# A change to a kernel

A Trainium2 kernel in raw Bass. Each change is traced through the code before it is run; then its result is given, and at the end why.

## The inputs

From the reference program:

~~~python
kernel_name = 'mk_decoder_postln_d1_seqx_r8_bbb4d6'
~~~

The reference program's inputs, by name, type and shape:

~~~text
x: float32 [16, 128, 128]
ctx_1024: float32 [16, 128, 128]
L0_attn_ln_gamma: float32 [128]
L0_attn_ln_beta: float32 [128]
L0_attn_w_qkv: float32 [128, 3072]
L0_attn_w_out: float32 [1024, 128]
L0_attn_b_out: float32 [128]
L0_ffn_gate_w: float32 [128, 8]
L0_ffn_gate_b: float32 [8]
L0_ffn_w1: float32 [8, 128, 512]
L0_ffn_b1: float32 [8, 512]
L0_ffn_w2: float32 [8, 512, 128]
L0_ffn_b2: float32 [8, 128]
L0_ffn_ln_g: float32 [128]
L0_ffn_ln_b: float32 [128]
~~~

## The kernel

This version passes the check below. Parts that the changes do not touch are left out, as marked.

~~~python
import math
from contextlib import ExitStack
import concourse.bass as bass
from concourse import mybir
F32 = mybir.dt.float32
F32R = mybir.dt.float32r
U32 = mybir.dt.uint32
I32 = mybir.dt.int32
ALU = mybir.AluOpType
ACT = mybir.ActivationFunctionType
AX = mybir.AxisListType
B, N, D = 16, 128, 128
H, HD = 16, 64
PAIRS = H // 2
QUADS = H // 4
E, F = 8, 512
FT = F // 128
CHUNK = 512
EPS = 1e-5
INV_TEMP = 1.0 / 0.9
CROSS_SCALE = float(D) ** -0.5
CHUNKS = [0, 2 * CHUNK, CHUNK, 3 * CHUNK, 4 * CHUNK, 5 * CHUNK]
ROPE_CHUNKS = 4
COS, SIN = 0, 1
SLOTS = 128
GROUPS = [(0, 10), (10, B)]
ROUTED = [(0, 5), (5, 8), (8, 10), (10, 13), (13, B)]
GROUP_OF = [0, 0, 0, 1, 1]
LAST_PART = [2, 4]
TOKENS = [N * (n1 - n0) for n0, n1 in GROUPS]
TILES = [(2 * T - E) // SLOTS + E for T in TOKENS]
FIRST = [0, TILES[0]]
ALL_TILES = sum(TILES)
STRIDE = [2048, 1024]
ROWS = [E * S for S in STRIDE]
TAKEN = ALL_TILES * SLOTS
W = D + E
FULL = [T // SLOTS for T in TOKENS]
SCATTERED = [32 * (n1 - n0) for n0, n1 in ROUTED]
RING, LEAD = 8, 4
W_RING = 6
Y_RING = 6
WIDE = 2
SETS = [(n, n + WIDE) for n in range(0, B, WIDE)]
FIRST_SETS = GROUPS[0][1] // WIDE
Z_RING = 3
PAD = 8
def head_of(t, j):
    return 4 * (t // 2) + j, t % 2
def made(count, most):
    return min(count, most)
class Turn:
    def __init__(self, b):
        self.b = b
    def has(self, k):
        return 0 <= self.b + k < B
    def ring(self, k):
        return (self.b + k) % 2
def turns(iteration):
    for b in range(-3, B + 3):
        iteration(Turn(b))
def after(eng, sem, count):
    if count > 0:
        eng.wait_ge(sem, count)
def decoder_kernel(nc, x, ctx_kv, w_qkv, w_out, b_out, gate_w, gate_b,
                   w1, w2, b2, ffn_g, ffn_b, rope, masks, route, ctx_t, vecs, out):
    with ExitStack() as stack:
        def sb(name, shape, dt=F32):
            return stack.enter_context(nc.sbuf_tensor(name, shape, dt))
        def sem(name):
            return stack.enter_context(nc.semaphore(name))
        x_slots = [nc.dram_tensor(f"x_slots_{g}", (ROWS[g], W), F32, kind="Internal").ap() for g in range(2)]
        y_tokens = nc.dram_tensor("y_tokens", (TAKEN + 2 * B * N, D), F32, kind="Internal").ap()
        ps = stack.enter_context(nc.psum_tensor("ps", [128, 8, 512], F32))
# ... lines 75 to 89 left out
        earlier = sb("earlier", [128, 128])
# ... lines 91 to 99 left out
        taken_row = routes[:, 162 + B:162 + B + ALL_TILES]
        ropes = sb("ropes", [128, 2, 2, HD])
        vec_cols = sb("vec_cols", [128, 2 + E * FT])
        gamma, beta = vec_cols[:, 0:1], vec_cols[:, 1:2]
# ... lines 104 to 112 left out
        table = sb("table", [128, 1])
        zeros = sb("zeros", [128, max(FULL) * W])
        wqkv_hi = sb("wqkv_hi", [128, 6, CHUNK], F32R)
        wqkv_lo = sb("wqkv_lo", [128, 6, CHUNK], F32R)
# ... lines 117 to 128 left out
        rot = sb("rot", [128, 2, CHUNK])
        qT = sb("qT", [128, 2, 2, PAIRS, N])
        kT = sb("kT", [128, 2, PAIRS, N])
        v_sb = sb("v_sb", [128, 2, H * HD])
        probs = sb("probs", [128, QUADS, 4, N])
        negmax = sb("negmax", [128, QUADS, 4])
# ... lines 135 to 194 left out
            def moments(self, dve, tiles, at=0, made=None):
                k = len(tiles)
                self.tiles_done += k
                for t, tile in enumerate(tiles):
                    if made is not None:
                        dve.wait_ge(s_mixed_pe, made + t + 1)
                    dve.bn_stats(self.stats[:, at + t, :], tile).then_inc(self.s_stats, 1)
                dve.wait_ge(self.s_stats, self.tiles_done)
                dve.memset(hold[:, :], 0.0)
                for t in range(k):
                    dve.bn_aggr(self.mv[:, at + t, :], self.stats[:, at + t, :]).then_inc(self.s_mv, 1)
                dve.wait_ge(self.s_mv, self.tiles_done)
                dve.tensor_scalar(self.veps[:, at:at + k], self.mv[:, at:at + k, 1], EPS, None,
                                  ALU.add).then_inc(self.s_veps, 1)
            def root(self, pool, n, k=1, at=0):
                pool.wait_ge(self.s_veps, n)
                pool.tensor_tensor(self.rstd[:, at:at + k], self.veps[:, at:at + k], half[:, :].to_broadcast([128, k]),
                                   ALU.pow).then_inc(self.s_rstd, 1)
            def deviation(self, act, n, k, at):
                act.wait_ge(self.s_veps, n)
                act.activation(self.veps[:, at:at + k], self.veps[:, at:at + k], ACT.Sqrt).then_inc(self.s_dev, 1)
            def invert(self, dve, n, k, at):
                dve.wait_ge(self.s_dev, n)
                dve.reciprocal(self.rstd[:, at:at + k], self.veps[:, at:at + k]).then_inc(self.s_rstd, 1)
        norm_x, norm_1, norm_2 = Norm("norm_x"), Norm("norm_1"), Norm("norm_2")
        norm_f, norm_3 = Norm("norm_f", Z_RING * WIDE), Norm("norm_3", Z_RING * WIDE)
        s_x = [sem("x_first_loaded"), sem("x_rest_loaded")]
        s_ident = sem("ident_loaded")
        s_rope = sem("rope_tables_loaded")
        s_bout = sem("b_out_loaded")
        s_const = sem("other_consts_loaded")
        s_wqkv = [sem(f"wqkv_chunk_{c}_loaded") for c in range(6)]
        s_ctx = [sem("ctx_even_loaded"), sem("ctx_odd_loaded")]
        s_w2 = sem("w2_loaded")
        s_cleared = [sem("x_slots_0_cleared"), sem("x_slots_1_cleared")]
        s_turned = sem("three_transposed")
        s_x2T = sem("x2_transposed")
        s_proj = sem("proj_made")
        s_rotT = sem("rot_transposed")
        s_scores = sem("scores_made")
        s_probsT = sem("probs_transposed")
        s_pv = sem("pv_made")
        s_attn = sem("attn_out_made")
        s_dots = sem("cross_dots_made")
        s_cprobsT = sem("cross_probs_transposed")
        s_cross = sem("cross_out_made")
        s_vec = sem("vec_cols_loaded")
        s_half = sem("half_set")
        s_blank = sem("other_heads_blanked")
        s_zeros = sem("zeros_set")
        s_wqkv_lo = [sem("wqkv_lo_made_by_VectorE"), sem("wqkv_lo_made_by_GpSimd")]
        s_xc = sem("xc_made")
        s_roped = sem("rope_products_made")
        s_negmax = sem("negmax_made")
        s_rden = sem("rden_made")
        s_heads = sem("heads_copied")
        s_y1 = sem("y1_made")
        s_x1 = sem("x1_made")
        s_cdots = sem("cross_dots_masked")
        s_cmax = sem("cross_max_made")
        s_cneg = sem("cross_negmax_made")
        s_crden = sem("cross_rden_made")
        s_y2 = sem("y2_made")
        s_x2 = sem("x2_made")
        s_wqkv_hi = sem("wqkv_hi_made")
        s_xn = sem("xn_made")
        s_rotT_sb = sem("rotT_copied")
        s_v = sem("v_copied")
        s_exp = sem("exp_made")
        s_probsT_sb = sem("probsT_copied")
        s_x1T_sb = sem("x1T_copied")
        s_cexp = sem("cross_exp_made")
        s_cprobsT_sb = sem("cross_probsT_copied")
        s_x2T_sb = sem("x2T_copied")
        s_rot = sem("rot_made")
        s_probs = sem("probs_normalised")
        s_biased = sem("x_biased")
        s_xn_lo = sem("xn_lo_made")
        s_logits = sem("logits_made")
# ... lines 274 to 310 left out
        def bcast(v):
            return v.rearrange("(a n) -> a n", a=1).to_broadcast([128, v.shape[0]])
        def group_of(u):
            g = 0 if u < TILES[0] else 1
            return g, u - FIRST[g]
        @block.sync
        def _(sp):
# ... lines 318 to 332 left out
            def clear(g, lo, per):
                dst = x_slots[g][lo:lo + 128 * per].rearrange("(p r) d -> p (r d)", p=128)
                sp.dma_start(dst, zeros[:, 0:per * W]).then_inc(s_cleared[g], 16)
            def clear_group(g, experts):
                for e in experts:
                    clear(g, e * STRIDE[g], FULL[g])
            def load_ctx(n):
                after(sp, s_cross, n - 1)
                sp.dma_start(ctx_in[:, n % 2, :], ctx_kv[n]).then_inc(s_ctx[n % 2], 16)
                sp.dma_start(ctxT_in[:, n % 2, :], ctx_t[n]).then_inc(s_ctx[n % 2], 16)
            def iteration(t):
                b = t.b
                if b == -1:
                    sp.wait_ge(s_zeros, 1)
                    clear_group(0, range(0, 4))
                if b == 0:
# ... lines 349 to 374 left out
            def scattered(tiles):
                for n in range(Y_RING):
                    sp.wait_ge(s_y_out[n], 16 * len(range(n, tiles, Y_RING)))
            def pair(k):
                n0, n1 = SETS[k]
                src = y_tokens[TAKEN + 2 * N * n0:TAKEN + 2 * N * n1].rearrange("(n p j) d -> p n (j d)", p=N, j=2)
                sp.dma_start(y_pair[:, n0:n1, :, :].rearrange("p n j d -> p n (j d)"), src).then_inc(s_paired[k], 16)
            def late_pair(n):
                src = y_tokens[TAKEN + 2 * N * n:TAKEN + 2 * N * (n + 1)].rearrange("(p j) d -> p (j d)", p=N)
                sp.dma_start(y_pair[:, n, :, :].rearrange("p j d -> p (j d)"), src).then_inc(s_paired_late[n - GROUPS[1][0]], 16)
# ... lines 385 to 399 left out
            for u in range(LEAD, ALL_TILES):
# ... lines 401 to 406 left out
                if u >= W_RING and u != FIRST[1]:
                    load_w1(u)
                if u == PAIRS_AT[0]:
                    scattered(TILES[0])
                if u in PAIRS_AT:
                    pair(PAIRS_AT.index(u))
            for k in range(FIRST_SETS - 1):
                store(k)
# ... lines 415 to 421 left out
        def _(act):
            act.dma_start(vec_cols[:, :], vecs).then_inc(s_vec, 16)
            act.dma_start(ident[:, :], masks[0]).then_inc(s_ident, 16)
            def wqkv_high(c):
                act.wait_ge(s_wqkv[c], 16)
                act.activation(wqkv_hi[:, c, :], wqkv_in[c], ACT.Copy).then_inc(s_wqkv_hi, 1)
            wqkv_high(0)
            act.wait_ge(s_vec, 16)
            def turned_copy(u):
                act.wait_ge(s_xt, u + 1)
                act.activation(xT[:, u % 3, :], xt_ps, ACT.Copy).then_inc(s_xt_sb, 1)
# ... lines 433 to 439 left out
            def begin():
                turned_copy(0)
                turned_copy(1)
            def begin_gelu():
                act.wait_ge(s_tiles, 1)
                e = act.value_load(expert_of[0][0:1, 0:1]).with_bounds(min_val=0, max_val=E - 1)
                gelu(0, 0, e)
                gelu(0, 1, e)
            def tile(u):
                if u + 1 < ALL_TILES:
                    g, t = group_of(u + 1)
                    if u + 1 == FIRST[1]:
                        act.wait_ge(s_tiles, 2)
                    e = act.value_load(expert_of[g][0:1, t:t + 1]).with_bounds(min_val=0, max_val=E - 1)
                if u + 2 < ALL_TILES:
                    turned_copy(u + 2)
                if u + 1 < ALL_TILES:
                    gelu(u + 1, 0, e)
                    gelu(u + 1, 1, e)
            def drain(b, slot):
                if (b, slot) == BEGIN:
                    begin()
                if (b, slot) == (B, 1):
                    begin_gelu()
                for u in EARLY.get((b, slot), []):
                    tile(u)
            def exps(b, t):
# ... lines 467 to 472 left out
            def probsT_copy(b, t):
                act.wait_ge(s_probsT, 4 * b + t + 1)
                after(act, s_pv, 2 * b + t // 2)
                act.activation(probsT[:, t % 2, :, :].rearrange("p a b -> p (a b)"), probsT_ps,
                               ACT.Copy).then_inc(s_probsT_sb, 1)
            def heads_copy(b, r, o):
                act.wait_ge(s_pv, 2 * b + o + 1)
                act.activation(headsT[:, r, 4 * o:4 * o + 4, :].rearrange("p a b -> p (a b)"), pv_ps,
                               ACT.Copy).then_inc(s_heads, 1)
            def rotT_copy(b, r, c):
# ... lines 483 to 487 left out
                else:
                    act.activation(qT[0:HD, r, 0, four, :], turned[0:HD], ACT.Copy)
                    act.activation(qT[HD:128, r, 1, four, :], turned[HD:128], ACT.Copy).then_inc(s_rotT_sb, 1)
            def iteration(t):
                b = t.b
# ... lines 493 to 559 left out
                ins.then_inc(s_gated, 1)
            def last_norm(k):
                n0, n1 = SETS[k]
                at = k % Z_RING * WIDE
                act.wait_ge(s_shift_3, k - FIRST_SETS + 1)
                for i in range(WIDE):
                    ins = act.activation(res[:, n0 + i, :], z2[:, k % Z_RING, i, :], ACT.Identity,
                                         bias=shift_3[:, at + i:at + i + 1], scale=norm_3.rstd[:, at + i:at + i + 1])
                ins.then_inc(s_res_act, 1)
            for u in range(EARLY_TILES, ALL_TILES):
                tile(u)
                if DIAGONALS_FROM <= u < DIAGONALS_FROM + B - GROUPS[1][0]:
                    n = GROUPS[1][0] + u - DIAGONALS_FROM
                    act.wait_ge(s_gsteps[1], 3)
                    act.wait_ge(s_probsT, 4 * B)
                    act.activation(diag[:, n - GROUPS[1][0], 0, :], ident[:, :], ACT.Copy,
                                   scale=pair_g[:, 2, n:n + 1]).then_inc(s_diag[0], 1)
                for k in MIX_AT:
                    if u == MIX_AT[k]:
                        gate_first(k)
            gate_first(FIRST_SETS - 1)
            act.activation(table[:, :], euler[:, :], ACT.Sqrt)
            for k in range(FIRST_SETS, len(SETS)):
                norm_f.deviation(act, k + 1, WIDE, k % Z_RING * WIDE)
            for k in range(FIRST_SETS, len(SETS)):
                norm_3.deviation(act, k + 1, WIDE, k % Z_RING * WIDE)
                if FIRST_SETS < k:
                    last_norm(k - 1)
        @block.gpsimd
        def _(pool):
            pool.memset(qT[HD:128, :, 0, :, :], 0.0).then_inc(s_blank, 1)
            pool.wait_ge(s_blank, 2)
            pool.wait_ge(s_half, 1)
            def wqkv_low(c):
                pool.wait_ge(s_wqkv_hi, c + 1)
                pool.tensor_tensor(wqkv_lo[:, c, :], wqkv_in[c], wqkv_hi[:, c, :],
                                   ALU.subtract).then_inc(s_wqkv_lo[1], 1)
            def gate_exp(g):
                pool.wait_ge(s_diff, g + 1)
                n0, n1 = GROUPS[g]
                pool.tensor_tensor(pair_g[:, 1, n0:n1], euler[:, :].to_broadcast([128, n1 - n0]), pair_g[:, 0, n0:n1],
                                   ALU.pow).then_inc(s_gexp, 1)
            def scatter(c, n, j):
                g = GROUP_OF[c]
                pool.wait_ge(s_rows, c + 1)
                pool.wait_ge(s_cleared[g], CLEARED)
                pool.indirect_dma_start(out=x_slots[g], out_offset=bass.IndirectOffsetOnAxis(ap=rows[:, j, n:n + 1], axis=0),
                                        in_=x_all[:, n, :], in_offset=None).then_inc(s_scattered[c], 16)
            def rotate(b, c):
                pool.wait_ge(s_roped, 4 * b + c + 1)
                after(pool, s_rotT, 4 * b + c - 1)
                o = rot[:, c % 2, :].rearrange("p (h s j) -> p h s j", s=2, j=HD // 2)
                co = rope_cos[:, c % 2, :].rearrange("p (h s j) -> p h s j", s=2, j=HD // 2)
                si = rope_sin[:, c % 2, :].rearrange("p (h s j) -> p h s j", s=2, j=HD // 2)
                pool.tensor_tensor(o, co, si[:, :, ::-1, :], ALU.add).then_inc(s_rot, 1)
            def normalise(b, t):
                pool.wait_ge(s_rden, 4 * b + t + 1)
                pool.tensor_tensor(probs[:, t, :, :], probs[:, t, :, :],
                                   rden[:, t, :].unsqueeze(2).to_broadcast([128, 4, N]),
                                   ALU.mult).then_inc(s_probs, 1)
            def shift(c):
                n0, n1 = ROUTED[c]
# ... lines 622 to 624 left out
            def send(u):
                n = u % Y_RING
                pool.wait_ge(s_y, u + 1)
                pool.indirect_dma_start(out=y_tokens, out_offset=bass.IndirectOffsetOnAxis(ap=y_to[:, n, :], axis=0),
                                        in_=y_out[:, n, :], in_offset=None).then_inc(s_y_out[n], 16)
            def drain(b, slot):
                for c, n, j in SCATTER_AT.get((b, slot), []):
                    scatter(c, n, j)
                if (b, slot) == (B, 0):
                    for c in range(3):
                        shift(c)
                if (b, slot) == (B, 2):
                    gate_exp(0)
                for u in EARLY.get((b, slot), []):
                    send(u)
            def iteration(t):
                b = t.b
                if t.has(-1):
                    normalise(b - 1, 3)
                if t.has(-3):
                    norm_2.root(pool, b - 2)
                if t.has(1):
                    rotate(b + 1, 0)
                if t.has(0):
                    normalise(b, 0)
                drain(b, 0)
                if t.has(1):
                    rotate(b + 1, 1)
                if b == -1:
                    wqkv_low(5)
                if t.has(0):
                    normalise(b, 1)
                if t.has(2):
                    pool.wait_ge(s_xn, 2 * (b + 3))
                    pool.tensor_tensor(xn_lo[:, t.ring(2), :], xn_f[:, t.ring(2), :], xn_hi[:, t.ring(2), :],
                                       ALU.subtract).then_inc(s_xn_lo, 1)
                drain(b, 1)
                if t.has(3):
                    norm_x.root(pool, b + 4)
                if b == -3:
                    pool.memset(zeros[:, :], 0.0).then_inc(s_zeros, 1)
                if b == -2:
                    wqkv_low(2)
                if t.has(1):
                    rotate(b + 1, 2)
                if t.has(-1):
                    norm_1.root(pool, b)
                if t.has(0):
                    normalise(b, 2)
                drain(b, 2)
                if t.has(1):
                    rotate(b + 1, 3)
                if t.has(2):
                    if b == -2:
                        pool.wait_ge(s_bout, 16)
                    pool.wait_ge(s_xc, b + 3)
                    pool.tensor_tensor(x_all[:, b + 2, 0:D], x_all[:, b + 2, 0:D], bout_bc[:, :], ALU.add).then_inc(s_biased, 1)
                drain(b, 3)
            turns(iteration)
            for u in range(EARLY_TILES, ALL_TILES):
                send(u)
                if LATE + 2 <= u < LATE + 2 + B - ROUTED[4][0]:
                    n = ROUTED[4][0] + u - LATE - 2
                    scatter(4, n, 0)
                    scatter(4, n, 1)
                if u == LATE + 6:
                    gate_exp(1)
                if DIAGONALS_FROM <= u < DIAGONALS_FROM + B - GROUPS[1][0]:
                    n = GROUPS[1][0] + u - DIAGONALS_FROM
                    pool.wait_ge(s_gsteps[1], 3)
                    pool.wait_ge(s_probsT, 4 * B)
                    pool.tensor_scalar(diag[:, n - GROUPS[1][0], 1, :], ident[:, :], pair_g[:, 3, n:n + 1], None,
                                       ALU.mult).then_inc(s_diag[1], 1)
                if u == SHIFT_AT:
                    shift(3)
                if u == SHIFT_AT + 2:
                    shift(4)
                for k in MIX_AT:
                    if u == MIX_AT[k] + 1:
                        norm_f.root(pool, k + 1, WIDE, k % Z_RING * WIDE)
                    if u == MIX_AT[k] + 2:
                        norm_3.root(pool, k + 1, WIDE, k % Z_RING * WIDE)
            k = FIRST_SETS - 1
            norm_f.root(pool, k + 1, WIDE, k % Z_RING * WIDE)
            norm_3.root(pool, k + 1, WIDE, k % Z_RING * WIDE)
        @block.vector
        def _(dve):
            dve.memset(euler[:, :], math.exp(INV_TEMP))
            dve.memset(half[:, :], -0.5).then_inc(s_half, 1)
            dve.memset(qT[0:HD, :, 1, :, :], 0.0).then_inc(s_blank, 1)
            def rope_products(b, c):
                dve.wait_ge(s_proj, 6 * b + c + 1)
                after(dve, s_rot, 4 * b + c - 1)
                p = proj_ps[c % 2].rearrange("p (h j) -> p h j", j=HD)
                for kind, dst in ((COS, rope_cos), (SIN, rope_sin)):
                    table = ropes[:, c % 2, kind, :].unsqueeze(1).to_broadcast([128, CHUNK // HD, HD])
                    ins = dve.tensor_tensor(dst[:, c % 2, :].rearrange("p (h j) -> p h j", j=HD), p, table, ALU.mult)
                ins.then_inc(s_roped, 1)
            def row_max(b, t):
                dve.wait_ge(s_scores, 4 * b + t + 1)
                dve.tensor_reduce(negmax[:, t, :], score_ps[t % 2].rearrange("p (h k) -> p h k", h=4), AX.X,
                                  ALU.max, negate=True).then_inc(s_negmax, 1)
            def recip(b, t):
                dve.wait_ge(s_exp, 4 * b + t + 1)
                dve.reciprocal(rden[:, t, :], den[:, t, :]).then_inc(s_rden, 1)
            def heads_copy(b, r, o):
                dve.wait_ge(s_pv, 2 * b + o + 1)
                dve.tensor_copy(headsT[:, r, 4 * o:4 * o + 4, :].rearrange("p a b -> p (a b)"),
                                pv_ps).then_inc(s_heads, 1)
            def normed(norm, n, dst, src):
                dve.wait_ge(norm.s_rstd, n)
                return dve.tensor_scalar(dst, src, norm.mv[:, 0, 0:1], norm.rstd[:, 0:1], ALU.subtract, ALU.mult)
            def logits_copy(n):
                dve.wait_ge(s_logits, n + 1)
                dve.tensor_tensor(logits[:, n, :], logits_ps, gateb_bc[:, :], ALU.add).then_inc(s_logits_sb, 1)
            def find_largest(n):
                dve.wait_ge(s_logits_sb, n + 1)
                dve.max(top[:, n, :], logits[:, n, :]).then_inc(s_top, 1)
            def find_experts(n):
                dve.wait_ge(s_top, n + 1)
                dve.max_index(top_at[:, n, :], top[:, n, :], logits[:, n, :]).then_inc(s_where, 1)
            def mark_experts(c):
                n0, n1 = ROUTED[c]
                full = [128, 2, n1 - n0, E]
                dve.wait_ge(s_where, n1)
                dve.tensor_tensor(hot[:, :, n0:n1, :], iota8.unsqueeze(1).unsqueeze(1).to_broadcast(full),
                                  top_at[:, n0:n1, 0:2].rearrange("p n j -> p j n").unsqueeze(3).to_broadcast(full),
                                  ALU.is_equal).then_inc(s_choice, 1)
            def add_marks(c):
                n0, n1 = ROUTED[c]
                k = n1 - n0
                at, count, steps = SUMS[c]
                dve.wait_ge(s_choice, CHOICE[c] + 1)
                dve.tensor_tensor(x_all[:, n0:n1, D:W], hot[:, 1, n0:n1, :],
                                  token_row[:, n0:n1].unsqueeze(2).to_broadcast([128, k, E]), ALU.add)
                if at > PAD:
                    dve.wait_ge(s_choice, CHOICE[c - 1] + 2 + SUMS[c - 1][2])
                    dve.tensor_copy(sums[0][:, PAD, :], carried[:, :])
                dve.tensor_tensor(sums[0][:, at:at + k, :], hot[:, 0, n0:n1, :], hot[:, 1, n0:n1, :],
                                  ALU.add).then_inc(s_choice, 1)
            def sum_step(c, step):
                at, count, steps = SUMS[c]
                src, dst = sums[step % 2], sums[(step + 1) % 2]
                lo, hi, back = PAD, PAD + count, 1 << step
                dve.wait_ge(s_choice, CHOICE[c] + 2 + step)
                ins = dve.tensor_tensor(dst[:, lo:hi, :], src[:, lo:hi, :], src[:, lo - back:hi - back, :], ALU.add)
                ins.then_inc(s_choice if step < steps - 1 else s_summed, 1)
            def carry_sum(c):
                at, count, steps = SUMS[c]
                dve.wait_ge(s_summed, c + 1)
                dve.tensor_copy(carried[:, :], sums[steps % 2][:, PAD + count - 1, :]).then_inc(s_choice, 1)
            def take_ranks(c):
                n0, n1 = ROUTED[c]
                k = n1 - n0
                dve.wait_ge(s_rank, c + 1)
                if COUNTED[c]:
                    dve.tensor_copy(counts[:, :], count_ps[0:1, :]).then_inc(s_tsteps[GROUP_OF[c]], 1)
                dve.tensor_tensor(row_e[:, 0:k, :], rank_ps[:, 0:k * E].rearrange("p (n e) -> p n e", e=E),
                                  first_row[GROUP_OF[c]].unsqueeze(1).to_broadcast([128, k, E]), ALU.add).then_inc(s_rsteps, 1)
            def pick_rows(c):
                n0, n1 = ROUTED[c]
                k = n1 - n0
                dve.wait_ge(s_rsteps, 3 * c + 1)
                dve.tensor_tensor(row_p[:, :, 0:k, :], hot[:, :, n0:n1, :],
                                  row_e[:, 0:k, :].unsqueeze(1).to_broadcast([128, 2, k, E]), ALU.mult).then_inc(s_rsteps, 1)
            def make_rows(c):
                n0, n1 = ROUTED[c]
                dve.wait_ge(s_rsteps, 3 * c + 2)
                dve.tensor_reduce(row_f[:, :, 0:n1 - n0], row_p[:, :, 0:n1 - n0, :], AX.X, ALU.add).then_inc(s_rsteps, 1)
                dve.wait_ge(s_rsteps, 3 * c + 3)
                dve.tensor_copy(rows[:, :, n0:n1], row_f[:, :, 0:n1 - n0]).then_inc(s_rows, 1)
            def count_tiles(g):
                K = FULL[g]
                dve.wait_ge(s_tsteps[g], 1)
                dve.tensor_tensor(filled[:, :, 0:K], counts[:, :].unsqueeze(2).to_broadcast([1, E, K]),
                                  fills[:, 0:K].unsqueeze(1).to_broadcast([1, E, K]), ALU.is_gt).then_inc(s_tsteps[g], 1)
                dve.wait_ge(s_tsteps[g], 2)
                dve.tensor_reduce(tiles_of[:, :], filled[:, :, 0:K], AX.X, ALU.add).then_inc(s_tsteps[g], 1)
                dve.wait_ge(s_tsteps[g], 3)
                dve.tensor_tensor(ends_p[:, :, :], upto, tiles_of[:, :].unsqueeze(1).to_broadcast([1, E, E]),
                                  ALU.mult).then_inc(s_tsteps[g], 1)
                dve.wait_ge(s_tsteps[g], 4)
                dve.tensor_reduce(ends[:, :], ends_p[:, :, :], AX.X, ALU.add).then_inc(s_tsteps[g], 1)
            def place_tiles(g):
                T = TILES[g]
                dve.wait_ge(s_tsteps[g], 5)
                dve.tensor_tensor(past[:, 0:T, :], tile_no[:, 0:T].unsqueeze(2).to_broadcast([1, T, E]),
                                  ends[:, :].unsqueeze(1).to_broadcast([1, T, E]), ALU.is_ge).then_inc(s_tsteps[g], 1)
                dve.wait_ge(s_tsteps[g], 6)
                dve.tensor_reduce(tile_e[:, 0:T], past[:, 0:T, :], AX.X, ALU.add)
                dve.tensor_tensor(past_p[:, 0:T, :], past[:, 0:T, :], tiles_of[:, :].unsqueeze(1).to_broadcast([1, T, E]),
                                  ALU.mult).then_inc(s_tsteps[g], 1)
                dve.wait_ge(s_tsteps[g], 7)
                dve.tensor_reduce(tile_s[:, 0:T], past_p[:, 0:T, :], AX.X, ALU.add).then_inc(s_tsteps[g], 1)
                dve.tensor_scalar(expert_of[g][:, :], tile_e[:, 0:T], float(E - 1), None, ALU.min)
            def list_tiles(g):
                T = TILES[g]
                dve.wait_ge(s_tsteps[g], 8)
                dve.scalar_tensor_tensor(tile_r[:, 0:T], tile_s[:, 0:T], -float(SLOTS), tile_row[:, 0:T], ALU.mult,
                                         ALU.add).then_inc(s_tsteps[g], 1)
                dve.wait_ge(s_tsteps[g], 9)
                dve.scalar_tensor_tensor(tile_s[:, 0:T], tile_e[:, 0:T], float(STRIDE[g]), tile_r[:, 0:T], ALU.mult,
                                         ALU.add).then_inc(s_tsteps[g], 1)
                dve.wait_ge(s_tsteps[g], 10)
                dve.tensor_scalar(row_of[g][:, :], tile_s[:, 0:T], float(ROWS[g] - SLOTS), None, ALU.min).then_inc(s_tiles, 1)
            def gate_difference(g):
                n0, n1 = GROUPS[g]
                dve.wait_ge(s_top, n1)
                dve.tensor_tensor(pair_g[:, 0, n0:n1], top[:, n0:n1, 1], top[:, n0:n1, 0], ALU.subtract).then_inc(s_diff, 1)
            def gate_pair(g):
                n0, n1 = GROUPS[g]
                dve.wait_ge(s_gexp, g + 1)
                d, e, g0, g1 = (pair_g[:, j, n0:n1] for j in range(4))
                dve.tensor_scalar(d, e, 1.0, None, ALU.add).then_inc(s_gsteps[g], 1)
                dve.wait_ge(s_gsteps[g], 1)
                dve.reciprocal(g0, d).then_inc(s_gsteps[g], 1)
                dve.wait_ge(s_gsteps[g], 2)
                dve.tensor_tensor(g1, e, g0, ALU.mult).then_inc(s_gsteps[g], 1)
            def tile(u):
                g, t = group_of(u)
                n = u % Y_RING
                if t == 0:
                    dve.wait_ge(s_tiles, g + 1)
                e = dve.value_load(expert_of[g][0:1, t:t + 1]).with_bounds(min_val=0, max_val=E - 1)
                dve.wait_ge(s_oe, u + 1)
                after(dve, s_y_out[n], 16 * (u // Y_RING))
                dve.tensor_tensor(y_to[:, n, :], x_in[:, u % RING, bass.ds(e + D, 1)], taken_row[:, u:u + 1], ALU.max)
                dve.tensor_tensor(y_out[:, n, :], oe_ps[u % 2], b2_bc[:, bass.ds(e * D, D)], ALU.add).then_inc(s_y, 1)
            def drain(b, slot):
                for c, first in enumerate(CHOSEN):
                    if (b, slot) == (first, 2):
                        mark_experts(c)
                    if (b, slot) == (first, 3):
                        add_marks(c)
                        sum_step(c, 0)
                    if (b, slot) == (first + 1, 0):
                        for step in range(1, SUMS[c][2]):
                            sum_step(c, step)
                    if (b, slot) == (first + 1, 2):
                        if not COUNTED[c]:
                            carry_sum(c)
                        take_ranks(c)
                    if (b, slot) == (first + 1, 3):
                        pick_rows(c)
                        if c == LAST_PART[0]:
                            count_tiles(0)
                        make_rows(c)
                if (b, slot) == (15, 0):
                    place_tiles(0)
                if (b, slot) == (15, 1):
                    list_tiles(0)
                if (b, slot) == (B, 1):
                    gate_difference(0)
                if (b, slot) == (B + 1, 0):
                    gate_pair(0)
                for u in EARLY.get((b, slot), []):
                    tile(u)
            def wqkv_low(c):
                dve.wait_ge(s_wqkv_hi, c + 1)
                dve.tensor_tensor(wqkv_lo[:, c, :], wqkv_in[c], wqkv_hi[:, c, :],
                                  ALU.subtract).then_inc(s_wqkv_lo[0], 1)
            def iteration(t):
                b = t.b
                if t.has(0):
                    row_max(b, 0)
                if t.has(-1) and b < ACT_HEADS:
                    heads_copy(b - 1, t.ring(-1), 0)
                if t.has(-3):
                    dve.wait_ge(s_cross, b - 2)
                    dve.wait_ge(s_crden, b - 2)
                    dve.scalar_tensor_tensor(y2[:, :], small_ps, cden[:, 1:2], x1[:, t.ring(-3), :], ALU.mult,
                                             ALU.add).then_inc(s_y2, 1)
                    dve.wait_ge(s_y2, b - 2)
                    norm_2.moments(dve, [y2[:, :]])
                if t.has(1):
                    rope_products(b + 1, 0)
                if b == -1:
                    wqkv_low(3)
                if t.has(0):
                    recip(b, 0)
                drain(b, 0)
                if t.has(0):
                    row_max(b, 1)
                if t.has(-3):
                    normed(norm_2, b - 2, x_all[:, b - 3, 0:D], y2[:, :]).then_inc(s_x2, 1)
                if t.has(-4):
                    find_largest(b - 4)
                if t.has(1):
                    rope_products(b + 1, 1)
                if t.has(0):
                    recip(b, 1)
                drain(b, 1)
                if t.has(0):
                    row_max(b, 2)
                if t.has(-1) and b < ACT_HEADS:
                    heads_copy(b - 1, t.ring(-1), 1)
                if t.has(-2):
                    dve.wait_ge(s_dots, b - 1)
                    dve.tensor_tensor(cdots[:, :], small_ps, cmask[:, :], ALU.add).then_inc(s_cdots, 1)
                    dve.wait_ge(s_cdots, b - 1)
                    dve.tensor_reduce(cneg[:, 0:1], cdots[:, :], AX.X, ALU.max, negate=True).then_inc(s_cmax, 1)
                    dve.wait_ge(s_cmax, b - 1)
                    dve.tensor_scalar(cneg[:, 1:2], cneg[:, 0:1], CROSS_SCALE, None, ALU.mult).then_inc(s_cneg, 1)
                if t.has(-4):
                    find_experts(b - 4)
                if t.has(1):
                    rope_products(b + 1, 2)
                if t.has(3):
                    dve.wait_ge(s_x[0 if b + 3 < 2 else 1], 16)
                    norm_x.moments(dve, [x_all[:, b + 3, 0:D]])
                if b == -2:
                    wqkv_low(1)
                if t.has(0):
                    recip(b, 2)
                if t.has(1):
                    rope_products(b + 1, 3)
                if b == -1:
                    wqkv_low(4)
                if t.has(-1):
                    dve.wait_ge(s_attn, b)
                    dve.wait_ge(s_biased, b)
                    dve.tensor_tensor(y1[:, :], small_ps, x_all[:, b - 1, 0:D], ALU.add).then_inc(s_y1, 1)
                    dve.wait_ge(s_y1, b)
                    norm_1.moments(dve, [y1[:, :]])
                drain(b, 2)
                if t.has(0):
                    row_max(b, 3)
                if t.has(3):
                    after(dve, s_turned, b + 2)
                    normed(norm_x, b + 4, xc[:, t.ring(3), :], x_all[:, b + 3, 0:D]).then_inc(s_xc, 1)
                if t.has(-1):
                    normed(norm_1, b, x1[:, t.ring(-1), :], y1[:, :]).then_inc(s_x1, 1)
                if t.has(-2):
                    dve.wait_ge(s_cexp, b - 1)
                    dve.reciprocal(cden[:, 1:2], cden[:, 0:1]).then_inc(s_crden, 1)
                if t.has(0):
                    recip(b, 3)
                if t.has(-3):
                    logits_copy(b - 3)
                drain(b, 3)
                if b == -3:
                    dve.memset(ones[:, :], 1.0)
                    for buf in sums:
                        dve.memset(buf[:, 0:PAD, :], 0.0)
                    wqkv_low(0)
                if b == -2:
                    dve.wait_ge(s_rope, 16)
                if b == 0:
# ... lines 973 to 986 left out
                else:
                    mixed = [mix_ps[n - GROUPS[1][0]] for n in range(*SETS[k])]
                norm_f.moments(dve, mixed, at, None if k < FIRST_SETS else SETS[k][0] - GROUPS[1][0])
                for i in range(WIDE):
                    ins = dve.scalar_tensor_tensor(z1[:, k % Z_RING, i, :], mixed[i], norm_f.mv[:, at + i, 0:1],
                                                   ffng_bc[:, :], ALU.subtract, ALU.mult)
                ins.then_inc(s_z, 1)
            def add_residual(k):
                n0, n1 = SETS[k]
                at = k % Z_RING * WIDE
                dve.wait_ge(norm_f.s_rstd, k + 1)
                dve.wait_ge(s_shifted, 3 if k < FIRST_SETS else len(ROUTED))
                dve.wait_ge(s_z, k + 1)
                for i in range(WIDE):
                    ins = dve.scalar_tensor_tensor(z2[:, k % Z_RING, i, :], z1[:, k % Z_RING, i, :],
                                                   norm_f.rstd[:, at + i:at + i + 1], x_all[:, n0 + i, 0:D], ALU.mult, ALU.add)
                ins.then_inc(s_y3, 1)
                dve.wait_ge(s_y3, k + 1)
                norm_3.moments(dve, [z2[:, k % Z_RING, i, :] for i in range(WIDE)], at)
            def last_norm(k):
                n0, n1 = SETS[k]
                at = k % Z_RING * WIDE
                dve.wait_ge(norm_3.s_rstd, k + 1)
                for i in range(WIDE):
                    ins = dve.tensor_scalar(res[:, n0 + i, :], z2[:, k % Z_RING, i, :], norm_3.mv[:, at + i, 0:1],
                                            norm_3.rstd[:, at + i:at + i + 1], ALU.subtract, ALU.mult)
                ins.then_inc(s_res, 1)
            for u in range(EARLY_TILES, ALL_TILES):
                tile(u)
                if u == LATE:
                    find_largest(B - 1)
                    find_experts(B - 1)
                    mark_experts(4)
                if u == LATE + 1:
                    add_marks(4)
                    for step in range(SUMS[4][2]):
                        sum_step(4, step)
                if u == LATE + 2:
                    take_ranks(4)
                    pick_rows(4)
                    make_rows(4)
                if u == LATE + 3:
                    count_tiles(1)
                if u == LATE + 4:
                    place_tiles(1)
                if u == LATE + 5:
                    list_tiles(1)
                    gate_difference(1)
                if u == LATE + 14:
                    gate_pair(1)
                for k in MIX_AT:
                    if u == MIX_AT[k] + 3:
                        last_norm(k)
                    if u == MIX_AT[k]:
                        mix(k)
                    if u == MIX_AT[k] + 1:
                        centre(k)
                    if u == MIX_AT[k] + 2:
                        add_residual(k)
            def invert(norm, k):
                norm.invert(dve, k - FIRST_SETS + 1, WIDE, k % Z_RING * WIDE)
            def shift_of(k):
                at = k % Z_RING * WIDE
                dve.wait_ge(norm_3.s_rstd, k + 1)
# ... lines 1051 to 1068 left out
        def _(pe):
# ... lines 1070 to 1084 left out
            def turned_copied(b):
                after(pe, s_x1T_sb, made(b - 1, B))
                after(pe, s_xn, made(2 * (b + 3), 2 * B))
            def transpose_rot(b, c):
                pe.wait_ge(s_rot, 4 * b + c + 1)
                after(pe, s_rotT_sb, 4 * b + c)
                if c == 0:
                    turned_copied(b - 1)
                if c == 1:
                    after(pe, s_x2T_sb, b - 3)
                if c == 2:
                    after(pe, s_cprobsT_sb, b - 2)
                for p in range(4):
                    ins = pe.transpose(turn_ps[:, p * N:(p + 1) * N], rot[:, c % 2, p * 128:(p + 1) * 128], ident[:, :])
                ins.then_inc(s_rotT, 1)
            def turn_three(t):
                b = t.b
                after(pe, s_rotT_sb, made(4 * b + 4, 4 * B))
                after(pe, s_cprobsT_sb, made(b - 2, B))
                turned_copied(b - 1)
                if t.has(-2):
                    pe.wait_ge(s_x1, b - 1)
                    ins = pe.transpose(turn_ps[:, 0:N], x1[:, t.ring(-2), :], ident[:, :])
                if t.has(2):
                    pe.wait_ge(s_xc, b + 3)
                    ins = pe.transpose(turn_ps[:, 2 * N:3 * N], xc[:, t.ring(2), :], ident[:, :])
                ins.then_inc(s_turned, 1)
            def scores(b, r, t):
                pe.wait_ge(s_rotT_sb, 4 * b + (2 if t < 2 else 4))
                after(pe, s_exp, 4 * b + t - 1)
                if b == 0 and t == 0:
                    pe.wait_ge(s_blank, 2)
                for j in range(4):
                    pair, side = head_of(t, j)
                    ins = pe.matmul(score_ps[t % 2][:, j * N:(j + 1) * N], qT[:, r, side, pair, :], kT[:, r, pair, :],
                                    start=True, stop=True)
                ins.then_inc(s_scores, 1)
            def transpose_probs(b, t):
                pe.wait_ge(s_probs, 4 * b + t + 1)
                after(pe, s_probsT_sb, 4 * b + t)
                for j in range(4):
                    ins = pe.transpose(probsT_ps[:, j * N:(j + 1) * N], probs[:, t, j, :], ident[:, :])
                ins.then_inc(s_probsT, 1)
            def values(b, r, o):
                pe.wait_ge(s_probsT_sb, 4 * b + 2 * o + 2)
                pe.wait_ge(s_v, 2 * b + 2)
                after(pe, s_heads, 2 * b + o)
                for j in range(8):
                    quad = 2 * o + j % 2
                    pair, side = head_of(quad, j // 2)
                    h = 2 * pair + side
                    ins = pe.matmul(pv_ps[HD * side:HD * side + HD, (j // 2) * N:(j // 2 + 1) * N],
                                    v_sb[:, r, h * HD:(h + 1) * HD], probsT[:, quad % 2, j // 2, :],
                                    start=True, stop=True)
                ins.then_inc(s_pv, 1)
            def router(n, r):
                pe.wait_ge(s_x2T_sb, n + 1)
                pe.wait_ge(s_y1, made(n + 3, B))
                pe.wait_ge(s_cdots, made(n + 2, B))
                if n + 3 in RANKED:
                    pe.wait_ge(s_rsteps, 3 * RANKED.index(n + 3) + 1)
                pe.matmul(logits_ps, x2T[:, r, :], gatew[:, :], start=True, stop=True).then_inc(s_logits, 1)
# ... lines 1147 to 1196 left out
            def tile(u):
                g, t = group_of(u)
                if u == FIRST[1]:
                    pe.wait_ge(s_tiles, 2)
                e = pe.value_load(expert_of[g][0:1, t:t + 1]).with_bounds(min_val=0, max_val=E - 1)
                if u + 2 < ALL_TILES:
                    turn_tile(u + 2)
                if u + 1 < ALL_TILES:
                    hidden(u + 1, 0)
                expert_out(u, 0, e)
                if u + 1 < ALL_TILES:
                    hidden(u + 1, 1)
                expert_out(u, 1, e)
            def drain(b, slot):
                if (b, slot) == BEGIN:
                    pe.wait_ge(s_tiles, 1)
                    begin()
                for u in EARLY.get((b, slot), []):
                    tile(u)
            def iteration(t):
# ... lines 1217 to 1297 left out
            for u in range(EARLY_TILES, ALL_TILES):
                tile(u)
                if u == LATE + 1:
                    ranks(4)
            pe.wait_ge(s_rsteps, 3 * 4 + 1)
            pe.wait_ge(s_diag[0], B - GROUPS[1][0])
            pe.wait_ge(s_diag[1], B - GROUPS[1][0])
            for k in range(FIRST_SETS, len(SETS)):
                for i, n in enumerate(range(*SETS[k])):
                    pe.wait_ge(s_paired_late[n - GROUPS[1][0]], 16)
                    place = mix_ps[n - GROUPS[1][0]]
                    pe.matmul(place, diag[:, n - GROUPS[1][0], 0, :], y_pair[:, n, 0, :], start=True, stop=False)
                    ins = pe.matmul(place, diag[:, n - GROUPS[1][0], 1, :], y_pair[:, n, 1, :], start=False, stop=True)
                    ins.then_inc(s_mixed_pe, 1)
VECTOR_LOWS, POOL_LOWS = [0, 1, 3, 4], [2, 5]
CONSTS = 16 * 9
CLEARED = 16 * (E + 1)
ROUTE_COLS = 162 + B + ALL_TILES
SUMS = [(PAD, 5, 3), (PAD + 1, 4, 2), (PAD + 1, 3, 2), (PAD, 3, 2), (PAD + 1, 4, 2)]
BEGIN = (B, 0)
EARLY = {(B, 1): [0], (B, 2): [1, 2], (B, 3): [3], (B + 1, 0): [4], (B + 1, 1): [5], (B + 1, 2): [6], (B + 1, 3): [7],
         (B + 2, 0): [8], (B + 2, 1): [9], (B + 2, 2): [10], (B + 2, 3): [11]}
EARLY_TILES = 12
LATE = 12
ACT_HEADS = 8
CHOSEN = [n1 + 3 for n0, n1 in ROUTED[0:4]]
RANKED = [first + 1 for first in CHOSEN]
SCATTER_AT = {(10, 0): [(0, 0, 0)], (10, 1): [(0, 0, 1)], (10, 2): [(0, 1, 0)], (10, 3): [(0, 1, 1)],
              (11, 0): [(0, 2, 0)], (11, 1): [(0, 2, 1)], (11, 2): [(0, 3, 0)], (11, 3): [(0, 3, 1)],
              (12, 0): [(0, 4, 0)], (12, 1): [(0, 4, 1)],
              (13, 0): [(1, 5, 0)], (13, 1): [(1, 5, 1)], (13, 2): [(1, 6, 0)], (13, 3): [(1, 6, 1)],
              (14, 0): [(1, 7, 0)], (14, 1): [(1, 7, 1)],
              (14, 3): [(2, 8, 0), (2, 8, 1)], (15, 0): [(2, 9, 0), (2, 9, 1)],
              (17, 3): [(3, 10, 0), (3, 10, 1)], (18, 0): [(3, 11, 0), (3, 11, 1)], (18, 1): [(3, 12, 0), (3, 12, 1)]}
COUNTED = [False, False, True, False, True]
SHIFT_AT = 22
CHOICE = [sum(1 + SUMS[q][2] + (not COUNTED[q]) for q in range(c)) for c in range(len(ROUTED))]
PAIRS_AT = [33, 36, 39, 42, 44]
MIX_AT = {0: 31, 1: 34, 2: 37, 3: 40}
DIAGONALS_FROM = 27
_INS = ['x', 'ctx_1024', 'L0_attn_w_qkv', 'L0_attn_w_out', 'L0_attn_b_out',
        'L0_ffn_gate_w', 'L0_ffn_gate_b', 'L0_ffn_w1', 'L0_ffn_w2', 'L0_ffn_b2', 'L0_ffn_ln_g',
        'L0_ffn_ln_b']
def shape_constants():
    import numpy as np
    inv = (1.0 / 10000.0 ** (np.arange(0, HD, 2, dtype=np.float32) / np.float32(HD))).astype(np.float32)
    angle = np.arange(N, dtype=np.float32)[:, None] * inv[None, :]
    sin, cos = np.sin(angle), np.cos(angle)
    table = np.stack([np.concatenate([cos, cos], 1), np.concatenate([sin, -sin], 1)], 1)
    rope = np.stack([table * np.float32(HD ** -0.5), table], 1).astype(np.float32)
    masks = np.zeros((3, 128, 128), np.float32)
    masks[0] = np.eye(128)
    masks[1] = np.triu(np.ones((128, 128)), 1) * -1e10
    masks[2] = np.triu(np.ones((128, 128)), 1)
    experts = np.arange(E)
    line = np.concatenate([experts, experts * STRIDE[0], experts * STRIDE[1], np.arange(12) * SLOTS,
                           (experts[None, :] <= experts[:, None]).reshape(-1), np.arange(31), np.arange(31) * SLOTS])
    line = np.broadcast_to(line, (128, line.size))
    place = np.arange(128)[:, None]
    token_row = TAKEN + 2 * (N * np.arange(B)[None, :] + place)
    taken_row = SLOTS * np.arange(ALL_TILES)[None, :] + place
    route = np.concatenate([line, token_row, taken_row], 1).astype(np.float32)
    return {"rope": rope, "masks": masks, "route": route}
def kernel(**inputs):
    import numpy as _np
    import concourse.bacc as _bacc
    from concourse import mybir as _mybir
    from concourse.bass_utils import run_bass_kernel_spmd as _run
    nc = _bacc.Bacc("TRN2", target_bir_lowering=False, num_devices=1)
# ... lines 1367 to 1372 left out
    for name, a in given:
        arrays[f"in_{name}_dram"] = a
        args.append(nc.dram_tensor(f"in_{name}_dram", a.shape, _mybir.dt.from_np(a.dtype), kind="ExternalInput").ap())
    args.append(nc.dram_tensor("out_0_dram", (B, N, D), F32, kind="ExternalOutput").ap())
# ... lines 1377 to 1380 left out
~~~

## The check

Each version is built for the chip and then run in the instruction-level simulator with its race detector on. The run must end, and the outputs must be finite and agree with the reference within bounds. A version can fail by a data race, a semaphore race, a deadlock, NaN or inf, wrong values, a read of memory that it has not written, or a refusal by the build. The simulator fills memory that was never written with NaN and refuses most reads of bytes that still belong to an earlier tile.

## Change 1, to the kernel above

~~~diff
--- before.py
+++ after.py
@@ -240,7 +240,7 @@
         s_cross = sem("cross_out_made")
         s_vec = sem("vec_cols_loaded")
         s_half = sem("half_set")
-        s_blank = sem("other_heads_blanked")
+        s_blank = [sem("other_heads_blanked_by_GpSimd"), sem("other_heads_blanked_by_VectorE")]
         s_zeros = sem("zeros_set")
         s_wqkv_lo = [sem("wqkv_lo_made_by_VectorE"), sem("wqkv_lo_made_by_GpSimd")]
         s_xc = sem("xc_made")
@@ -587,8 +587,10 @@
                     last_norm(k - 1)
         @block.gpsimd
         def _(pool):
-            pool.memset(qT[HD:128, :, 0, :, :], 0.0).then_inc(s_blank, 1)
-            pool.wait_ge(s_blank, 2)
+            pool.memset(zeros[:, :], 0.0).then_inc(s_zeros, 1)
+            pool.wait_ge(s_zeros, 1)
+            pool.memset(qT[HD:128, 0, 0, :, :], 0.0).then_inc(s_blank[0], 1)
+            pool.wait_ge(s_blank[0], 1)
             pool.wait_ge(s_half, 1)
             def wqkv_low(c):
                 pool.wait_ge(s_wqkv_hi, c + 1)
@@ -662,8 +664,11 @@
                 if t.has(3):
                     norm_x.root(pool, b + 4)
                 if b == -3:
-                    pool.memset(zeros[:, :], 0.0).then_inc(s_zeros, 1)
+                    pool.wait_ge(s_xc, 1)
+                    pool.memset(qT[HD:128, 1, 0, :, :], 0.0).then_inc(s_blank[0], 1)
+                    pool.wait_ge(s_blank[0], 2)
                 if b == -2:
+                    pool.wait_ge(s_xc, 2)
                     wqkv_low(2)
                 if t.has(1):
                     rotate(b + 1, 2)
@@ -711,7 +716,7 @@
         def _(dve):
             dve.memset(euler[:, :], math.exp(INV_TEMP))
             dve.memset(half[:, :], -0.5).then_inc(s_half, 1)
-            dve.memset(qT[0:HD, :, 1, :, :], 0.0).then_inc(s_blank, 1)
+            dve.memset(qT[0:HD, :, 1, :, :], 0.0).then_inc(s_blank[1], 1)
             def rope_products(b, c):
                 dve.wait_ge(s_proj, 6 * b + c + 1)
                 after(dve, s_rot, 4 * b + c - 1)
@@ -866,12 +871,10 @@
                         take_ranks(c)
                     if (b, slot) == (first + 1, 3):
                         pick_rows(c)
+                        make_rows(c)
                         if c == LAST_PART[0]:
                             count_tiles(0)
-                        make_rows(c)
                 if (b, slot) == (15, 0):
-                    place_tiles(0)
-                if (b, slot) == (15, 1):
                     list_tiles(0)
                 if (b, slot) == (B, 1):
                     gate_difference(0)
@@ -879,6 +882,9 @@
                     gate_pair(0)
                 for u in EARLY.get((b, slot), []):
                     tile(u)
+                if (b, slot) == (B + 2, 3):
+                    find_largest(B - 1)
+                    find_experts(B - 1)
             def wqkv_low(c):
                 dve.wait_ge(s_wqkv_hi, c + 1)
                 dve.tensor_tensor(wqkv_lo[:, c, :], wqkv_in[c], wqkv_hi[:, c, :],
@@ -898,8 +904,8 @@
                     norm_2.moments(dve, [y2[:, :]])
                 if t.has(1):
                     rope_products(b + 1, 0)
-                if b == -1:
-                    wqkv_low(3)
+                if b == B - 1:
+                    place_tiles(0)
                 if t.has(0):
                     recip(b, 0)
                 drain(b, 0)
@@ -911,6 +917,8 @@
                     find_largest(b - 4)
                 if t.has(1):
                     rope_products(b + 1, 1)
+                if b == -1:
+                    wqkv_low(3)
                 if t.has(0):
                     recip(b, 1)
                 drain(b, 1)
@@ -929,6 +937,8 @@
                     find_experts(b - 4)
                 if t.has(1):
                     rope_products(b + 1, 2)
+                if b == -1:
+                    wqkv_low(4)
                 if t.has(3):
                     dve.wait_ge(s_x[0 if b + 3 < 2 else 1], 16)
                     norm_x.moments(dve, [x_all[:, b + 3, 0:D]])
@@ -938,8 +948,6 @@
                     recip(b, 2)
                 if t.has(1):
                     rope_products(b + 1, 3)
-                if b == -1:
-                    wqkv_low(4)
                 if t.has(-1):
                     dve.wait_ge(s_attn, b)
                     dve.wait_ge(s_biased, b)
@@ -1014,10 +1022,7 @@
             for u in range(EARLY_TILES, ALL_TILES):
                 tile(u)
                 if u == LATE:
-                    find_largest(B - 1)
-                    find_experts(B - 1)
                     mark_experts(4)
-                if u == LATE + 1:
                     add_marks(4)
                     for step in range(SUMS[4][2]):
                         sum_step(4, step)
@@ -1113,7 +1118,8 @@
                 pe.wait_ge(s_rotT_sb, 4 * b + (2 if t < 2 else 4))
                 after(pe, s_exp, 4 * b + t - 1)
                 if b == 0 and t == 0:
-                    pe.wait_ge(s_blank, 2)
+                    pe.wait_ge(s_blank[0], 2)
+                    pe.wait_ge(s_blank[1], 1)
                 for j in range(4):
                     pair, side = head_of(t, j)
                     ins = pe.matmul(score_ps[t % 2][:, j * N:(j + 1) * N], qT[:, r, side, pair, :], kT[:, r, pair, :],
@@ -1327,13 +1333,13 @@
               (12, 0): [(0, 4, 0)], (12, 1): [(0, 4, 1)],
               (13, 0): [(1, 5, 0)], (13, 1): [(1, 5, 1)], (13, 2): [(1, 6, 0)], (13, 3): [(1, 6, 1)],
               (14, 0): [(1, 7, 0)], (14, 1): [(1, 7, 1)],
-              (14, 3): [(2, 8, 0), (2, 8, 1)], (15, 0): [(2, 9, 0), (2, 9, 1)],
+              (15, 0): [(2, 8, 0), (2, 8, 1)], (15, 1): [(2, 9, 0), (2, 9, 1)],
               (17, 3): [(3, 10, 0), (3, 10, 1)], (18, 0): [(3, 11, 0), (3, 11, 1)], (18, 1): [(3, 12, 0), (3, 12, 1)]}
 COUNTED = [False, False, True, False, True]
 SHIFT_AT = 22
 CHOICE = [sum(1 + SUMS[q][2] + (not COUNTED[q]) for q in range(c)) for c in range(len(ROUTED))]
-PAIRS_AT = [33, 36, 39, 42, 44]
-MIX_AT = {0: 31, 1: 34, 2: 37, 3: 40}
+PAIRS_AT = [36, 38, 40, 42, 44]
+MIX_AT = {0: 33, 1: 36, 2: 39, 3: 42}
 DIAGONALS_FROM = 27
 _INS = ['x', 'ctx_1024', 'L0_attn_w_qkv', 'L0_attn_w_out', 'L0_attn_b_out',
         'L0_ffn_gate_w', 'L0_ffn_gate_b', 'L0_ffn_w1', 'L0_ffn_w2', 'L0_ffn_b2', 'L0_ffn_ln_g',
~~~

### Trace

1. Diff in order.
 - `s_blank` becomes two semaphores.
 - Pool start: `zeros` memset first, then only ring 0 of `qT[HD:128, ., 0]`, each waited.
 - Pool b=-3: wait `s_xc` 1, ring 1 memset, wait `s_blank[0]` 2. Pool b=-2: wait `s_xc` 2 before `wqkv_low(2)`.
 - DVE blank memset raises `s_blank[1]`.
 - `make_rows` goes before `count_tiles`. `place_tiles(0)` goes to b=15 before `recip(b, 0)`. `list_tiles(0)` goes to (15,0).
 - `find_largest(15)` and `find_experts(15)` go to (18,3).
 - `wqkv_low(3)` goes after `rope_products(0, 1)`, `wqkv_low(4)` after `rope_products(0, 2)`.
 - `add_marks(4)` and its sums go to u=12.
 - PE waits on both blanks.
 - `SCATTER_AT` for n=8,9 goes later; `PAIRS_AT` and `MIX_AT` change.

2. Blanking. PE before scores(0): `pe.wait_ge(s_blank[0], 2)` and `pe.wait_ge(s_blank[1], 1)`. Pool raises [0] exactly twice, DVE raises [1] once. The writes are partitions 64-127 side 0 (rings 0 and 1) and partitions 0-63 side 1. ACT's `rotT_copy` writes `qT[0:HD, r, 0]` and `qT[HD:128, r, 1]`, disjoint from both. Ring 1 is first read at b=1, behind the b=0 wait. Pool no longer waits for DVE's blank, but uses only `half` and `euler`; `s_half` is raised on DVE's second memset, and the Trainium skill gives VectorE a strict FIFO queue, so `euler` is older. No byte is left uncovered.

3. Does Pool's wait `s_xc` 1 at b=-3 block? It follows `norm_x.root(pool, 1)`. DVE at b=-3 runs `norm_x.moments`, raising `s_veps`, then `normed(norm_x, 1, ...)`, which needs `s_rstd` 1 from that root, and `after(dve, s_turned, -1)` is void. So `s_xc` reaches 1. `wqkv_low(0)` on DVE comes after it.

4. Wait `s_xc` 2 at b=-2. It follows `norm_x.root(pool, 2)`. DVE before its second xc: moments, then `wqkv_low(1)`, needing `s_wqkv_hi` 2 from ACT, and `after(s_turned, 0)` is void. Could ACT's second high copy depend on Pool's later `wqkv_low(2)`? That product feeds the third projection chunk, and DVE's `wqkv_low(1)` feeds the second, which the in-order `s_proj` count puts first. ACT's placement is in left-out lines. A dependence on chunk 2's projection before high copy 1 would have blocked chunk 1 itself. No printed line makes a cycle.

5. `zeros`: Pool sets it and `sp.wait_ge(s_zeros, 1)` still precedes `clear_group`. One increment, as before.

6. `wqkv_low(3)` after `rope_products(0, 1)`: that wait is `s_proj` 2, two chunks, needing lows 0 and 1 on DVE's semaphore. `rope_products(0, 2)` waits `s_proj` 3 and needs Pool's low 2. `rope_products(0, 3)` waits `s_proj` 4 and needs low 3, now issued earlier on the same queue. DVE's order of lows stays 0,1,3,4, matching `VECTOR_LOWS`.

7. `wqkv_low(4)` now comes before moments and `rope_products(0, 3)`; it waits `s_wqkv_hi` 5. Could ACT reach high copy 4 only after `rope_products(0, 3)`? ACT's iteration is left out. Pool's `wqkv_low(5)` waits `s_wqkv_hi` 6 before `rotate(0, 2)` and before `norm_x.root(3)`, in the passing kernel. So ACT makes all six without those two. The product of rope 3 goes to `rotate(0, 3)`, later still; its other effect is to free `proj_ps[1]` for the sixth chunk, which needs low 5 and therefore high copy 5. Neither can be a precondition of high copy 4. The moved moments feed root 3, also excluded. The cycle does not exist.

8. Tile lists. CHOSEN = [8, 11, 13, 16], so part 2 ends at (14,3): pick_rows gives `s_rsteps` 8; make_rows waits 8, then 9, its own increment, and raises `s_rows` 3. `count_tiles(0)` waits `s_tsteps[0]` 1 (take_ranks at (14,2)) and takes it to 5. `place_tiles(0)` at b=15 waits 5, 6, 7 and leaves 8. `list_tiles(0)` in (15,0) waits 8, 9, 10 and raises `s_tiles`. `tile_e` has no increment of its own but is older than the op that raises 7. Chain complete.

9. Router for n=15. At b=18 DVE runs `logits_copy(15)` (s_logits_sb 16) and then `drain(18, 3)`: tile(11), `find_largest(15)` waiting 16, `find_experts(15)` waiting `s_top` 16. Turn b=18 exists, range ends at B+2. `find_largest(14)` and `find_experts(14)` were earlier in the same turn. `s_where` reaches 16, and `mark_experts(4)` waits 16.

10. Part 4 sums at u=12. CHOICE = [0, 5, 9, 12, 16]. mark raises 17; add_marks waits 17, then 12+2+2=16 for `carried`; raises 18; sum_step 0 waits 18, raises 19; sum_step 1 waits 19, raises `s_summed` 5. Overwriting `sums[0]`, which held part 3's result: PE's ranks(3) lines are left out, but DVE waited `s_rank` 4 in take_ranks(3) at (17,2). PE runs `ranks(4)` after tile(13); DVE's take_ranks(4) stays at u=14, waiting `s_rank` 5. No loop between them.

11. Scatter of n=8,9 at (15,0),(15,1) waits `s_rows` 3 (from (14,3)) and stays ahead of `shift(2)` at (16,0) on Pool. Two increments per n and the count is unchanged. SP's load lines are left out.

12. Pairs and mixes. TILES = [27, 19], ALL_TILES = 46. mix(0) follows DVE tile(33); pair(0) is issued by SP at u=36. Is that a deadlock? SP must get through loads 34 to 36. `W_RING` 6 makes w1 slot 36 depend on tile 30, `RING` 8 makes x slot 36 depend on tile 28; both are behind tile 33 on every engine. Load bodies are left out, but even two tiles further ahead needs tile 32. `scattered(27)` needs sends up to tile 26, which are past. ACT's `gate_first(0)` follows its tile(33), with gelu(34) already issued.
 Middle: mix(1) 36, pair(1) 38, needing tile 32. mix(2) 39, pair 40, tile 34. mix(3) 42, pair 42, tile 36. pair(4) at 44; mix(4) is after the loop.

13. Pool roots. `norm_f.root(0)` is at u=34 after send(34), which needs DVE tile(34); DVE's centre(0) follows that tile at 34, add_residual(0) at 35 waits the root. Last: mix 42, centre 43, residual 44, last_norm(3) 45, and u=45 exists. Pool roots for k=3 at 43 and 44. Ring 0 of z1 for k=3 at 43 comes after last_norm(0) at 36; slot 1 for k=4 after last_norm(1) at 39; slot 2 for k=5 after last_norm(2) at 42; slot 0 for k=6 after last_norm(3) at 45. mix and gate_first internals are partly left out; their spacing of three tiles is unchanged. Each `s_paired` wait belongs to its own k.

14. Weighing: every count agrees and every moved wait has an earlier producer. The riskiest change is mix(0) at 33 against pair(0) at 36, closed by the six-deep w1 ring; next is the ring 1 blank, closed by `pe.wait_ge(s_blank[0], 2)`. The forecast is that the version passes.

Verdict before the run: it passes the check (chance of passing: 88 in 100).

### Result

The version passed the check. It also gave the right result on a Trainium2 chip.

## Why change 1 passed

A near version failed with a data race:

~~~text
RaceCondition: Serialization hazard (Pool instruction with Q7 core 4 writing SBUF partitions 64-79 then Pool instruction with Q7 core 0 writing SBUF partitions 64-79): the earlier instruction is Pool instruction #5 and engine Pool is only synchronized with Pool instructions through #4 when the current instruction issues; two Q7 cores both reading, or both writing, the same 16 SBUF partitions at the same time can corrupt data and hang the Pool engine (seen on trn2 hardware). Make the Pool engine wait for the earlier instruction's completion before it issues the current one.
Earlier instruction:
[cut]
~~~

From that version to this one:

~~~diff
--- before.py
+++ after.py
@@ -589,4 +589,5 @@
         def _(pool):
             pool.memset(zeros[:, :], 0.0).then_inc(s_zeros, 1)
+            pool.wait_ge(s_zeros, 1)
             pool.memset(qT[HD:128, 0, 0, :, :], 0.0).then_inc(s_blank[0], 1)
             pool.wait_ge(s_blank[0], 1)
~~~

The easiest place to break was the start of the Pool queue. The change puts `pool.memset(zeros[:, :], 0.0)`, whose operand starts at partition 0, directly in front of `pool.memset(qT[HD:128, 0, 0, :, :], 0.0)`, whose operand starts at partition 64. Cores are counted from the operand's start partition, so core 4 writes partitions 64-79 in the first memset and core 0 writes them in the second. The two write different buffers, yet two cores on the same 16 partitions at once can corrupt data and hang the engine. That rule comes from the message. The skill's GPSIMD page supports it in part: consecutive Pool instructions are no barrier between the cores.

`pool.wait_ge(s_zeros, 1)` makes Pool wait for the first memset. The near version differs from this one only by lacking that line, and its message names exactly this: core 4, then core 0, both writing partitions 64-79. The message's named ids are cut, so the pair is identified by those cores and partitions and by the one-line difference.

The opposite change, from start 64 back to start 0, is covered by `pool.wait_ge(s_blank[0], 1)` and, after the ring 1 blank, by `pool.wait_ge(s_blank[0], 2)`. Before that blank, `pool.wait_ge(s_xc, 1)` follows the root through DVE's `normed`, which waits for `s_rstd`.

The trace in hindsight. The forecast was right, but the trace missed the risk that the near version exposes. Steps 2 and 5 check bytes and counts only and never look at the Pool neighbours' start partitions; `pool.wait_ge(s_zeros, 1)` appears only in step 1 as "each waited". Step 14 names `mix(0)` against `pair(0)` as riskiest, which no run supports.

Step 4's "No printed line makes a cycle" is true as worded but is no proof about ACT: its placement is left out, as the step itself says. That is an open doubt, which the pass settles for this build.

Steps 4, 7, 10, 12 and 13 rest partly on left-out lines. The pass settles their doubts about deadlock. The counts in steps 8 to 10 recount correctly.

To carry over. When a change puts two Pool compute instructions with different start partitions next to each other, map each one's cores from its own start, and look for a wait on the earlier one's completion even where the buffers differ.
